# A change to a kernel

A Trainium2 kernel in raw Bass. Each change is traced through the code before it is run; then its result is given, and at the end why.

## The inputs

The reference program's inputs, by name, type and shape:

~~~text
x: float32 [8, 128, 256]
ctx_2048: float32 [8, 128, 256]
L0_attn_norm_w: float32 [256]
L0_attn_wq: float32 [2048, 256]
L0_attn_wk: float32 [2048, 256]
L0_attn_wv: float32 [2048, 256]
L0_attn_wo: float32 [256, 2048]
L0_attn_qA: float32 [16, 256]
L0_attn_qB: float32 [2048, 16]
L0_attn_kA: float32 [16, 256]
L0_attn_kB: float32 [2048, 16]
L0_attn_vA: float32 [16, 256]
L0_attn_vB: float32 [2048, 16]
L0_attn_oA: float32 [16, 2048]
L0_attn_oB: float32 [256, 16]
L0_xattn_time_decay: float32 [256]
L0_xattn_time_first: float32 [256]
L0_ffn_gate_cp: float32 [2033]
L0_ffn_up_cp: float32 [2033]
L0_ffn_down_cp: float32 [2033]
~~~

## The kernel

This version passes the check below. Parts that the changes do not touch are left out, as marked.

~~~python
from contextlib import ExitStack
import concourse.bass as bass
from concourse import mybir
F32 = mybir.dt.float32
F32R = mybir.dt.float32r
BF16 = mybir.dt.bfloat16
I32 = mybir.dt.int32
ALU = mybir.AluOpType
ACT = mybir.ActivationFunctionType
AX = mybir.AxisListType
P = 128
B, T, D = 8, 128, 256
H, DH = 16, 128
RANK = 16
WINDOW = 64
INTER = 1024
PAIRS = H // 2
GROUPS = 2
GB = B // GROUPS
GT = GB * T
DC = D // P
UNITS = PAIRS * GROUPS * 2
IB = INTER // P
CHUNK = 256
COLUMNS = D * INTER // P
RMS_EPS = 1e-6
LN_EPS = 1e-5
LORA_SCALE = 1.0 / RANK
NO_STATE = -1e38
FORGET = -2e38
MASKED = -3e38
RING = 4
BLK_Q0, BLK_K0, BLK_LV = 0, 1, 2
BLK_Q1, BLK_K1, BLK_V0 = 3, 4, 5
BLK_Q2, BLK_K2, BLK_LWO, BLK_GEN = 7, 8, 9, 10
BLK_LQK0, BLK_Q3, BLK_K3, BLK_V1, BLK_LQK1 = 13, 14, 15, 16, 18
PAIR_BLOCKS = 19
FIRST_BLOCKS = 4
BLK_Q = [BLK_Q0, BLK_Q1, BLK_Q2, BLK_Q3]
BLK_K = [BLK_K0, BLK_K1, BLK_K2, BLK_K3]
MID = {BLK_Q0: 0, BLK_K0: 1, BLK_Q1: 2, BLK_K1: 3, BLK_Q2: 4, BLK_K2: 5, BLK_GEN: 6, BLK_GEN + 1: 7,
       BLK_GEN + 2: 8, BLK_Q3: 9, BLK_K3: 10}
PAIR_MIDS = 11
CHUNKS = GROUPS * DC
FIRST_MIDS = 2
def block_at(p, k):
    if isinstance(p, int) and p == PAIRS - 1 and k > BLK_LQK0:
        k -= 1
    return FIRST_BLOCKS + PAIR_BLOCKS * p + k
def mid_at(p, k):
    return FIRST_MIDS + PAIR_MIDS * p + MID[k]
def bank_user_before(p, k):
    if k >= RING:
        return block_at(p, k - RING)
    if isinstance(p, int) and p == 0:
        return [2, 0, 1, 3][k]
    return block_at(p - 1, {0: BLK_V1, 1: BLK_V1 + 1, 2: BLK_LQK1, 3: BLK_K3}[k])
def wait_for(engine, sem, count):
    if isinstance(count, int) and count <= 0:
        return
    engine.wait_ge(sem, count)
def decoder_layer(nc, x, ctx_t, small, consts, lora_a, lora_b, w_qkv, w_o, knots, spline, piece, out):
    with ExitStack() as stack:
        def sb(name, shape, dt=F32):
            return stack.enter_context(nc.sbuf_tensor(name, shape, dt))
        def ps(name):
            return stack.enter_context(nc.psum_tensor(name, [P, 512], F32))
        def sem(name):
            return stack.enter_context(nc.semaphore(name))
# ... lines 70 to 82 left out
        lb = sb("lb", [96, 3 * D], F32R)
        w_raw = sb("w_raw", [P, 3, 512])
        wo_raw = sb("wo_raw", [P, 512])
        w_sum = sb("w_sum", [P, 2, 512])
# ... lines 87 to 128 left out
        la_raw = scan_bufs[0:96, 0:2, :].rearrange("p a n -> p (a n)")[:, 0:4 * D].rearrange("p (k n) -> p k n", k=4)
        raw_part = [w_raw[:, n, :].rearrange("p (b t) -> p b t", b=GB) for n in range(3)]
        out_gap, e_old, e_new = [q_t[0], raw_part[0]], [q_t[1], raw_part[1]], [k_t[0], raw_part[2]]
        state_gap = [v_now[1][:, 2 * n:2 * n + 2, :].rearrange("p a n -> p (a n)").rearrange("p (b t) -> p b t", b=GB)
# ... lines 133 to 146 left out
        got_ident, got_cst = sem("got_ident"), sem("got_cst")
        got_lb, got_w, got_wo = sem("got_lb"), sem("got_w"), sem("got_wo")
        got_knots, got_tab, got_second, got_v = sem("got_knots"), sem("got_tab"), sem("got_second"), sem("got_v")
        stored = sem("stored")
# ... lines 151 to 165 left out
        ot_full, ot_hi_ready, ot_ready = sem("ot_full"), sem("ot_hi_ready"), sem("ot_ready")
        wo_full, acc_added = sem("wo_full"), sem("acc_added")
        stats_step, stats_ready, ln_step, ln_inv_ready, ln_ready = (
            sem("stats_step"), sem("stats_ready"), sem("ln_step"), sem("ln_inv_ready"), sem("ln_ready"))
# ... lines 170 to 187 left out
        def weight_views(w, p, part):
            if w < 2:
                dst = fw[w][part][:, bass.ds(CHUNK * p, CHUNK)].rearrange("p (h i) -> p h i", h=DC)
                return dst, made[:, w, :].rearrange("p (i h) -> p h i", h=DC)
            per = CHUNK // IB
            dst = fw[w][part][:, :].rearrange("p (i h) -> p i h", i=IB)[:, :, bass.ds(per * p, per)]
            return dst, made[:, w, :].rearrange("p (h i) -> p i h", i=IB)
        block = stack.enter_context(nc.Block())
        @block.sync
        def _(sp):
            def three_times(dst, src):
                for n in range(3):
                    ins = sp.dma_start(dst[32 * n:32 * n + 32], src)
                    yield ins
            def load_lora_b(e):
                for ins in three_times(lb_raw, lora_b[bass.ds(e, 1), :, :].rearrange("a r n -> (a r) n")):
                    ins.then_inc(got_lb, 16)
            def load_w(p):
                sp.dma_start(w_raw[:, :, :].rearrange("p k n -> p (k n)"),
                             w_qkv[bass.ds(p, 1), :, :].rearrange("a p n -> (a p) n")).then_inc(got_w, 16)
            def load_wo(p):
                sp.dma_start(wo_raw[:, :], w_o[bass.ds(p, 1), :, :].rearrange("a p n -> (a p) n")
                             ).then_inc(got_wo, 16)
            def load_spline(p):
                sp.dma_start(knot_rows[:, :], knots[bass.ds(p, 1), :, :].rearrange("a p n -> (a p) n")
                             ).then_inc(got_knots, 16)
                for n in range(3):
                    sp.dma_start(spline_tab[32 * n:32 * n + 32, :, :].rearrange("p k n -> p (k n)"),
                                 spline[bass.ds(p, 1), :, :].rearrange("a p n -> (a p) n")).then_inc(got_tab, 16)
            def load_piece(p):
                sp.dma_start(second[:, :], piece[bass.ds(p, 1), :, :].rearrange("a p n -> (a p) n")
                             ).then_inc(got_second, 16)
# ... lines 220 to 234 left out
            with sp.Fori(0, PAIRS - 1) as i:
                sp.wait_ge(blk_free, block_at(i, BLK_LV) + 1)
                load_w(i + 1)
                sp.wait_ge(coef_made, i + 1)
                load_spline(i + 1)
                sp.wait_ge(lb_ready, i + 2)
                load_lora_b(i + 2)
                sp.wait_ge(blk_free, block_at(i, BLK_LWO) + 1)
                load_wo(i + 1)
                sp.wait_ge(blk_free, block_at(i, BLK_GEN + 2) + 1)
                load_piece(i + 1)
            out_view = out.rearrange("b t d -> t b d")
# ... lines 247 to 250 left out
        @block.tensor
        def _(pe):
            def product(dst, lhs, rhs, first, last):
                (lh, ll), (rh, rl) = lhs, rhs
                pe.matmul(dst, lh, rh, start=first, stop=False, skip_group_check=True)
                pe.matmul(dst, lh, rl, start=False, stop=False, skip_group_check=True)
                return pe.matmul(dst, ll, rh, start=False, stop=last, skip_group_check=True)
            def bank_for(p, k):
                wait_for(pe, blk_free, bank_user_before(p, k) + 1)
                return ring[k % RING]
            def lora_qk(p, hh, k):
                bank = bank_for(p, k)
                for m in range(2):
                    for dc in range(DC):
                        n = 2 * m + dc
                        mm = pe.matmul(bank[:, P * n:P * n + P], la[:, m, P * dc:P * dc + P],
                                       lb[:, P * hh:P * hh + P], start=True, stop=True)
                mm.then_inc(blk_full, 1)
            def lora_v(p):
                bank = bank_for(p, BLK_LV)
                for dc in range(DC):
                    mm = pe.matmul(bank[:, 256 * dc:256 * dc + 256], la[:, 2, P * dc:P * dc + P],
                                   lb[:, 256:512], start=True, stop=True)
                mm.then_inc(blk_full, 1)
            def lora_o(p):
                wait_for(pe, lb_ready, p + 2)
                bank = bank_for(p, BLK_LWO)
                for hh in range(2):
                    mm = pe.matmul(bank[:, 256 * hh:256 * hh + 256], lb[:, 512 + P * hh:512 + P * hh + P],
                                   la[:, 3, :], start=True, stop=True)
                mm.then_inc(blk_full, 1)
            def project(p, c, m):
                g, hh = c // 2, c % 2
                wait_for(pe, w_ready, 4 * p + 1 + hh)
                bank = bank_for(p, (BLK_Q, BLK_K)[m][c])
                cols = slice(GT * g, GT * g + GT)
                for dc in range(DC):
                    w = [wqk[hh][part][:, 2 * m + dc, :] for part in range(2)]
                    mm = product(bank[:, :], w, (xt_hi[:, dc, cols], xt_lo[:, dc, cols]), dc == 0, dc == DC - 1)
                mm.then_inc(blk_full, 1)
            def values(p, g):
                wait_for(pe, w_ready, 4 * p + 3)
                for j in range(2):
                    bank = bank_for(p, (BLK_V0, BLK_V1)[g] + j)
                    for n in range(2):
                        b = GB * g + 2 * j + n
                        for dc in range(DC):
                            xs = [t[:, dc, T * b:T * b + T] for t in (xt_hi, xt_lo)]
                            mm = product(bank[:, 256 * n:256 * n + 256], xs, [wv[part][:, dc, :] for part in range(2)],
                                         dc == 0, dc == DC - 1)
                    mm.then_inc(blk_full, 1)
            def spline_weights(p, w):
                wait_for(pe, coef_ready, p + 1)
                bank = bank_for(p, BLK_GEN + w)
                pe.matmul(bank[:, :], phi[0:96, w, :], coef_hi[:, :, :].rearrange("p a n -> p (a n)"),
                          start=True, stop=False)
                pe.matmul(bank[:, :], phi[0:96, w, :], coef_lo[:, :, :].rearrange("p a n -> p (a n)"),
                          start=False, stop=True).then_inc(blk_full, 1)
            def scores(u, par):
                wait_for(pe, q_ready, u + 1)
                wait_for(pe, k_ready, u + 1)
                wait_for(pe, masked, u)
                for b in range(GB):
                    mm = pe.matmul(s_bank[:, T * b:T * b + T], q_t[par][:, b, :], k_t[par][:, b, :],
                                   start=True, stop=True)
                mm.then_inc(scores_ready, 1)
            def turn_probs(u, par):
                wait_for(pe, prob_ready, u + 1)
                wait_for(pe, ot_ready, u)
                for b in range(GB):
                    mm = pe.transpose(to_bank[:, T * b:T * b + T], prob[par][:, b, :], ident)
                mm.then_inc(pt_full, 1)
            def probs_v(u, p, c):
                g, hh = c // 2, c % 2
                wait_for(pe, pt_ready, u + 1)
                wait_for(pe, blk_free, block_at(p, (BLK_V0, BLK_V1)[g] + 1) + 1)
                for b in range(GB):
                    mm = pe.matmul(to_bank[:, T * b:T * b + T], v_now[g][:, b, DH * hh:DH * hh + DH], pt[:, b, :],
                                   start=True, stop=True)
                mm.then_inc(ot_full, 1)
            def out_project(u, p, c):
                g, hh = c // 2, c % 2
                wait_for(pe, ot_ready, u + 1)
                if hh == 0:
                    wait_for(pe, w_ready, 4 * p + 4)
                    wait_for(pe, acc_added, 1 + 4 * p + 2 * g)
                for b in range(GB):
                    o = (ot_hi[:, b, :], ot_lo[:, b, :])
                    mm = product(wo_bank[b // 2][:, 256 * (b % 2):256 * (b % 2) + 256], o,
                                 [wo[part][:, hh, :] for part in range(2)], hh == 0 and b % 2 == 0, hh == 1)
                mm.then_inc(wo_full, 1)
            def slot(s, p, c):
                static = isinstance(s, int)
                active = not static or s < UNITS
                if active:
                    project(p, c, 0)
                    project(p, c, 1)
                if not static or 0 <= s - 1 < UNITS:
                    scores(s - 1, (c + 1) % 2)
                if not static or 0 <= s - 2 < UNITS:
                    turn_probs(s - 2, c % 2)
                if not static or 0 <= s - 3 < UNITS:
                    out_project(s - 3, p - (c < 3), (c + 1) % 4)
                if active:
                    if c == 0:
                        lora_v(p)
                    if c == 1:
                        values(p, 0)
                    if c == 2:
                        lora_o(p)
                        spline_weights(p, 0)
                        spline_weights(p, 1)
                    if c == 3:
                        values(p, 1)
                        if not static or p + 1 < PAIRS:
                            lora_qk(p, 1, BLK_LQK1)
                if not static or 0 <= s - 2 < UNITS:
                    probs_v(s - 2, p - (c < 2), (c + 2) % 4)
                if active and c == 2:
                    spline_weights(p, 2)
                    if not static or p + 1 < PAIRS:
                        lora_qk(p, 0, BLK_LQK0)
            pe.wait_ge(la_ready, 1)
            pe.wait_ge(lb_ready, 1)
            for hh in range(2):
                for m in range(2):
                    for dc in range(DC):
                        n = 2 * m + dc
                        mm = pe.matmul(ring[1 + hh][:, P * n:P * n + P], la[:, m, P * dc:P * dc + P],
                                       lb[:, P * hh:P * hh + P], start=True, stop=True)
                mm.then_inc(blk_full, 1)
            def x_to_features(g, banks, full):
                for dc in range(DC):
                    for j in range(GB):
                        b = GB * g + j
                        wait_for(pe, x_normed, b + 1)
                        mm = pe.transpose(banks[dc][:, T * j:T * j + T], acc[:, b, P * dc:P * dc + P], ident)
                    mm.then_inc(full, 1)
            pe.wait_ge(got_ident, 16)
            x_to_features(0, (ring[0], ring[3]), blk_full)
            pe.wait_ge(blk_free, 4)
            slot(0, 0, 0)
            x_to_features(1, wo_bank, xt1_full)
            pe.wait_ge(phi_cast, 1)
            slot(1, 0, 1)
            pe.wait_ge(xt1_ready, DC)
            slot(2, 0, 2)
            slot(3, 0, 3)
            with pe.Fori(1, PAIRS - 1) as pair:
                for c in range(4):
                    slot(4 * pair + c, pair, c)
            for s in range(UNITS - 4, UNITS + 2):
                slot(s, s // 4, s % 4)
            def x1_to_channels(g):
                wait_for(pe, ln_ready, GB * (g + 1))
                wait_for(pe, blk_free, block_at(PAIRS - 1, BLK_V1 + 1) + 1)
                for c in range(DC):
                    for j in range(GB):
                        mm = pe.transpose(x1_bank[g][c][:, T * j:T * j + T],
                                          x_raw[:, GB * g + j, P * c:P * c + P], ident)
                    mm.then_inc(x1t_full, 1)
            def y_to_tokens(g):
                wait_for(pe, y_ready, DC * (g + 1))
                if g == 0:
                    wait_for(pe, masked, UNITS)
                    wait_for(pe, ot_ready, UNITS)
                for j, bank in enumerate((s_bank, to_bank)):
                    for n in range(2):
                        b = 2 * j + n
                        for c in range(DC):
                            mm = pe.transpose(bank[:, 256 * n + P * c:256 * n + P * c + P], y_t[c][:, b, :], ident)
                    mm.then_inc(y_full, 1)
            def x2_to_features(g):
                wait_for(pe, ln_ready, GB * (2 + g + 1))
                for c, bank in enumerate((s_bank, to_bank)):
                    for j in range(GB):
                        mm = pe.transpose(bank[:, T * j:T * j + T], x_raw[:, GB * g + j, P * c:P * c + P], ident)
                    mm.then_inc(x2t_full, 1)
            def down(g, ib):
                n = IB * g + ib
                wait_for(pe, inner_ready, n + 1)
                if ib == 0:
                    wait_for(pe, acc_added if g == 0 else down_added, 1 + 4 * PAIRS if g == 0 else 2 * g)
                for b in range(GB):
                    a = [part[:, b, :] for part in inner_parts[n % 2]]
                    mm = product(wo_bank[b // 2][:, 256 * (b % 2):256 * (b % 2) + 256], a,
                                 [fw[2][part][:, 256 * ib:256 * ib + 256] for part in range(2)],
                                 ib == 0 and b % 2 == 0, ib == IB - 1)
                mm.then_inc(down_full, 1)
            def ffn(g, after_up, after_down):
# ... lines 441 to 461 left out
            x1_to_channels(0)
            slot(UNITS + 2, PAIRS, 2)
            y_to_tokens(0)
            x1_to_channels(1)
# ... lines 466 to 470 left out
        def _(act):
            copy = nc.scalar.activation
            def halves(p, c, m):
                k = (BLK_Q, BLK_K)[m][c]
                s = 4 * p + c
                wait_for(act, blk_full, block_at(p, k) + 1)
                wait_for(act, (q_ready, k_ready)[m], s)
                bank = ring[k % RING]
                flat = turned[m][:, :, :].rearrange("p b t -> p (b t)")
                copy(flat[0:64, :], bank[64:128, :], ACT.Copy)
                copy(flat[64:128, :], bank[0:64, :], ACT.Copy).then_inc(blk_mid, 1)
            def high_weights(n_parity, dst, free):
                wait_for(act, blk_free, free)
                copy(dst, w_sum[:, n_parity, :], ACT.Copy).then_inc(w_hi_ready, 1)
            def lora_high(e):
                wait_for(act, got_lb, 48 * (e + 1))
                copy(lb[:, :], lb_raw[:, :], ACT.Copy).then_inc(lb_hi_ready, 1)
            def flat3(t):
                return t.rearrange("p a b -> p (a b)")
            def exponentials(u, par):
                wait_for(act, max_ready, u + 1)
                wait_for(act, inv_ready, u)
                for b in range(GB):
                    ins = copy(prob[par][:, b, :], prob[par][:, b, :], ACT.Exp,
                               bias=neg_max[:, b:b + 1], scale=1.0, accum_out=row_sum[:, b:b + 1])
                ins.then_inc(exp_ready, 1)
            def first_piece(p, w):
                k = BLK_GEN + w
                wait_for(act, blk_full, block_at(p, k) + 1)
                wait_for(act, fw_ready, 3 * p - 2 + w)
                copy(made[:, w, :], ring[k % RING][:, 0:CHUNK], ACT.Copy).then_inc(blk_mid, 1)
            def high_spline(p, w):
                wait_for(act, blk_free, block_at(p, BLK_GEN + w) + 1)
                dst, src = weight_views(w, p, 0)
                copy(dst, src, ACT.Copy).then_inc(fw_hi_ready, 1)
            def high_out(u):
                wait_for(act, ot_full, u + 1)
                wait_for(act, wo_full, u)
                copy(flat3(ot_hi[:, :, :]), to_bank[:, :], ACT.Copy).then_inc(ot_hi_ready, 1)
            def slot(s, p, c):
                static = isinstance(s, int)
                active = not static or s < UNITS
                if active:
                    halves(p, c, 0)
                    halves(p, c, 1)
                if not static or 0 <= s - 2 < UNITS:
                    wait_for(act, pt_full, s - 1)
                    wait_for(act, ot_full, s - 2)
                    copy(flat3(pt[:, :, :]), to_bank[:, :], ACT.Copy).then_inc(pt_ready, 1)
                if not static or 0 <= s - 1 < UNITS:
                    exponentials(s - 1, (c + 1) % 2)
                if active and c == 0:
                    wait_for(act, blk_full, block_at(p, BLK_LV) + 1)
                    high_weights(0, flat3(wv[0][:, :, :]), block_at(p, BLK_LV) + 1)
                if active and c == 1:
                    wait_for(act, blk_full, block_at(p, BLK_LV) + 1)
                    lora_high(p + 1)
                    wait_for(act, coef_made, p + 1)
                    if not static or p > 0:
                        wait_for(act, blk_full, block_at(p, BLK_GEN + 2) + 1 - PAIR_BLOCKS)
                    copy(flat3(coef_hi[:, :, :]), flat3(coef[:, :, :]), ACT.Copy).then_inc(coef_hi_ready, 1)
                if active and c == 2:
                    first_piece(p, 0)
                    first_piece(p, 1)
                    wait_for(act, blk_full, block_at(p, BLK_LWO) + 1)
                    wait_for(act, wo_full, 4 * p)
                    high_weights(1, flat3(wo[0][:, :, :]), block_at(p, BLK_LWO) + 1)
                    first_piece(p, 2)
                if not static or 0 <= s - 2 < UNITS:
                    high_out(s - 2)
                if c == 3 and (not static or p + 1 < PAIRS):
                    wait_for(act, blk_full, block_at(p, BLK_LQK1) + 1)
                    high_weights(1, flat3(wqk[1][0][:, :, :]), block_at(p, BLK_LQK1) + 1)
                if active and c == 2:
                    for w in range(3):
                        high_spline(p, w)
                    if not static or p + 1 < PAIRS:
                        wait_for(act, blk_full, block_at(p, BLK_LQK0) + 1)
                        high_weights(0, flat3(wqk[0][0][:, :, :]), block_at(p, BLK_LQK0) + 1)
            act.dma_start(cst[:, 0:2, :], consts[:, 0:2, :]).then_inc(got_ident, 16)
            act.dma_start(sm[:, :, :], small).then_inc(got_small, 16)
# ... lines 552 to 555 left out
            def sum_squares(g):
                wait_for(act, (got_x0, got_x1)[g], 16)
                for b in range(GB * g, GB * g + GB):
                    if b:
                        act.wait_ge(squared, b)
                    copy(squares[:, :], x_raw[:, b, :], ACT.Square, accum_out=sum_sq[:, b:b + 1]).then_inc(squared, 1)
            def x_high(g, banks, full, full_before, ready):
                act.wait_ge(got_small, 16)
                for dc in range(DC):
                    act.wait_ge(full, full_before + dc + 1)
                    copy(xt_hi[:, dc, GT * g:GT * g + GT], banks[dc][:, :], ACT.Copy, scale=sm[:, 0, dc:dc + 1]
                         ).then_inc(ready, 1)
# ... lines 568 to 575 left out
            copy(decay[:, :], sm[:, 1, :], ACT.Exp).then_inc(decay_exp, 1)
            slot(0, 0, 0)
            x_high(1, wo_bank, xt1_full, 0, xt1_hi_ready)
            for s in range(1, 4):
                slot(s, 0, s)
            with act.Fori(1, PAIRS - 1) as pair:
                for c in range(4):
                    slot(4 * pair + c, pair, c)
            for s in range(UNITS - 4, UNITS + 2):
                slot(s, s // 4, s % 4)
            def copy_k(n):
                g, c = n // DC, n % DC
                wait_for(act, x1t_full, n + 1)
                wait_for(act, exts_set, 5)
                wait_for(act, out_gap_ready, n - 1)
                wait_for(act, state_gap_ready, n - 1)
                copy(k_ext[n % 2][:, :, 1:], x1_bank[g][c][:, :].rearrange("p (b t) -> p b t", b=GB), ACT.Copy
                     ).then_inc(k_copied, 1)
            def exponential(n, buf, argument, ready, scale=1.0):
                wait_for(act, argument, n + 1)
                copy(buf, buf, ACT.Exp, scale=scale).then_inc(ready, 1)
            def exp_keep(n):
                exponential(n, keep[:, :, 1:], keep_arg, keep_ready)
            def exp_add_k(n):
                wait_for(act, state_gap_ready, n + 1)
                wait_for(act, add_v_ready, n)
                wait_for(act, bb_ready, n)
                copy(add_k[:, :, 1:], state_gap[n % 2], ACT.Relu).then_inc(add_k_arg, 1)
                exponential(n, add_k[:, :, 1:], add_k_arg, add_k_ready, scale=-1.0)
            def exp_old(n):
                wait_for(act, out_gap_ready, n + 1)
                wait_for(act, den_old_ready, n - 1)
                wait_for(act, num_old_ready, n - 1)
                copy(e_old[n % 2][:, :, :], out_gap[n % 2][:, :, :], ACT.Relu).then_inc(e_old_arg, 1)
                exponential(n, e_old[n % 2][:, :, :], e_old_arg, e_old_ready, scale=-1.0)
            def exp_new(n):
                exponential(n, e_new[n % 2][:, :, :], e_new_arg, e_new_ready)
            def x2_high(g):
                for c, bank in enumerate((s_bank, to_bank)):
                    wait_for(act, x2t_full, DC * g + c + 1)
                    copy(xt_hi[:, c, GT * g:GT * g + GT], bank[:, :], ACT.Copy).then_inc(x2t_hi, 1)
            def ffn(g, between):
                def high(n):
                    wait_for(act, up_used, n + 1)
                    wait_for(act, down_full, n - 1)
                    copy(flat3(inner_parts[n % 2][0][:, :, :]), flat3(gated[n % 2][:, :, :]), ACT.Copy
                         ).then_inc(inner_hi_ready, 1)
                for ib in range(IB):
                    n = IB * g + ib
                    wait_for(act, gate_full, n + 1)
                    wait_for(act, gate_used, n - 1)
                    copy(flat3(th[n % 2]), ring[2 * (n % 2)][:, :], ACT.Tanh, scale=0.5).then_inc(tanh_ready, 1)
                    if ib:
                        high(n - 1)
                    for step, chunk in between[ib]:
                        step(chunk)
                high(IB * g + IB - 1)
            copy_k(0)
            copy_k(1)
            for n in range(DC):
                for step in (exp_keep, exp_add_k, exp_old, exp_new):
                    step(n)
            copy_k(2)
            copy_k(3)
            x2_high(0)
            ffn(0, [[(exp_keep, 2), (exp_add_k, 2), (exp_old, 2), (exp_new, 2)], [],
                    [(exp_keep, 3), (exp_add_k, 3)], [(exp_old, 3), (exp_new, 3)], [], [], [], []])
            x2_high(1)
            ffn(1, [[]] * IB)
        @block.vector
        def _(dve):
            v = nc.vector
            def flat3(t):
                return t.rearrange("p a b -> p (a b)")
            def flat(t):
                return flat3(t[:, :, :])
            def low(dst, src, high):
                return v.tensor_tensor(dst, src, high.bitcast(F32), ALU.subtract)
            def cosine(p, c, m):
                k = (BLK_Q, BLK_K)[m][c]
                wait_for(dve, blk_mid, mid_at(p, k) + 1)
                wait_for(dve, (q_ready, k_ready)[m], 4 * p + c)
                v.tensor_tensor(straight[m][:, :, :], ring[k % RING][:, :].rearrange("p (b t) -> p b t", b=GB),
                                rope_cos[m].unsqueeze(1).to_broadcast([P, GB, T]), ALU.mult).then_inc(blk_free, 1)
            def sum_weights(n, parity, k, blk, raw, got, count):
                wait_for(dve, blk_full, blk + 1)
                wait_for(dve, got, count)
                wait_for(dve, w_ready, n - 1)
                v.scalar_tensor_tensor(w_sum[:, parity, :], ring[k % RING][:, :], LORA_SCALE, raw, ALU.mult, ALU.add
                                       ).then_inc(blk_free, 1)
            def lora_low(e):
                wait_for(dve, lb_hi_ready, e + 1)
                low(lb[32:64, :], lb_raw[32:64, :], lb[32:64, :]).then_inc(lb_ready, 1)
            def add_rotated(u, p, c, m, ready):
                dst = (q_t, k_t)[m][c % 2]
                wait_for(dve, turned_ready, 2 * u + m + 1)
                wait_for(dve, blk_free, block_at(p, (BLK_Q, BLK_K)[m][c]) + 1)
                wait_for(dve, scores_ready, u - 1)
                v.tensor_tensor(dst[:, :, :], straight[m][:, :, :], turned[m][:, :, :], ALU.add).then_inc(ready, 1)
            def add_to_acc(u, p, g):
                wait_for(dve, wo_full, u + 1)
                wait_for(dve, acc_added, 1 + 4 * p)
                for j in range(2):
                    part = acc[:, GB * g + 2 * j:GB * g + 2 * j + 2, :]
                    v.tensor_tensor(flat3(part), wo_bank[j][:, :], flat3(part), ALU.add).then_inc(acc_added, 1)
            def new_values(p, g, j):
                k = (BLK_V0, BLK_V1)[g] + j
                wait_for(dve, blk_full, block_at(p, k) + 1)
                v.tensor_copy(flat3(v_now[g][:, 2 * j:2 * j + 2, :]), ring[k % RING][:, :]).then_inc(blk_free, 1)
            def second_piece(p, w):
                k = BLK_GEN + w
                wait_for(dve, blk_mid, mid_at(p, k) + 1)
                wait_for(dve, got_second, 16 * (p + 1))
                dve.sem_inc(piece_due, 1)
                v.copy_predicated(made[:, w, :], second[:, :], ring[k % RING][:, CHUNK:2 * CHUNK]
                                  ).then_inc(blk_free, 1)
            def low_spline(p, w):
                wait_for(dve, fw_hi_ready, 3 * p + w + 1)
                dst, src = weight_views(w, p, 1)
                low(dst, src, weight_views(w, p, 0)[0]).then_inc(fw_ready, 1)
            def slot(s, p, c):
                static = isinstance(s, int)
                active = not static or s < UNITS
                if active and c == 3 and (not static or s >= 4):
                    add_to_acc(s - 4, p - 1, c // 2)
                if active:
                    cosine(p, c, 0)
                if not static or 0 <= s - 1 < UNITS:
                    par = (c + 1) % 2
                    wait_for(dve, scores_ready, s)
                    wait_for(dve, pt_full, s - 2)
                    v.tensor_tensor(prob[par][:, :, :], s_bank[:, :].rearrange("p (b t) -> p b t", b=GB),
                                    cst[:, 1, :].unsqueeze(1).to_broadcast([P, GB, T]), ALU.add).then_inc(masked, 1)
                    wait_for(dve, masked, s)
                    wait_for(dve, exp_ready, s - 1)
                    v.tensor_reduce(neg_max[:, :], prob[par][:, :, :], AX.X, ALU.max, negate=True
                                    ).then_inc(max_ready, 1)
                if active:
                    cosine(p, c, 1)
                    add_rotated(s, p, c, 0, q_ready)
                    add_rotated(s, p, c, 1, k_ready)
                if static and s >= UNITS and c == 2:
                    add_to_acc(s - 3, p - 1, 1)
                if not static or 0 <= s - 1 < UNITS:
                    wait_for(dve, exp_ready, s)
                    wait_for(dve, prob_ready, s - 1)
                    v.reciprocal(row_inv[:, :], row_sum[:, :]).then_inc(inv_ready, 1)
                if active:
                    if c == 0:
                        sum_weights(4 * p + 2, 0, BLK_LV, block_at(p, BLK_LV), w_raw[:, 2, :], got_w, 16 * (p + 1))
                    if c in (1, 3):
                        new_values(p, c // 2, 0)
                        new_values(p, c // 2, 1)
                    if c == 2:
                        sum_weights(4 * p + 3, 1, BLK_LWO, block_at(p, BLK_LWO), wo_raw[:, :], got_wo, 16 * (p + 1))
                    if c == 1:
                        lora_low(p + 1)
                    if c == 2:
                        for w in range(3):
                            second_piece(p, w)
                    if c == 3 and (not static or p + 1 < PAIRS):
                        sum_weights(4 * p + 5, 1, BLK_LQK1, block_at(p, BLK_LQK1), w_raw[:, 1, :], got_w, 16 * (p + 2))
                if c == 0 and (not static or s >= 4):
                    add_to_acc(s - 3, p - 1, 0)
                if static and s == UNITS:
                    dve.wait_ge(acc_added, 1 + 4 * (PAIRS - 1) + 2)
                    norm_stats(0, 0, acc)
                if not static or 0 <= s - 2 < UNITS:
                    wait_for(dve, ot_hi_ready, s - 1)
                    low(flat(ot_lo), to_bank[:, :], flat(ot_hi)).then_inc(ot_ready, 1)
                if active and c == 2:
                    if not static or p + 1 < PAIRS:
                        sum_weights(4 * p + 4, 0, BLK_LQK0, block_at(p, BLK_LQK0), w_raw[:, 0, :], got_w,
                                    16 * (p + 2))
                    for w in range(3):
                        low_spline(p, w)
            def norm_stats(n, g, src):
                half_at = n % 2
                wait_for(dve, ln_ready, GB * (n - 1))
                for j in range(GB):
                    v.bn_stats(stats[:, half_at, j, :], src[:, GB * g + j, :]).then_inc(stats_step, 1)
                for j in range(GB):
                    wait_for(dve, stats_step, GB * n + j + 1)
                    v.bn_aggr(mean_var[:, half_at, j, :], stats[:, half_at, j, :]).then_inc(stats_ready, 1)
            def norm_apply(n, g, src):
                half_at = n % 2
                wait_for(dve, ln_inv_ready, n + 1)
                wait_for(dve, stats_ready, GB * n + GB)
                for j in range(GB):
                    b = GB * g + j
                    v.tensor_scalar(x_raw[:, b, :], src[:, b, :], mean_var[:, half_at, j, 0:1],
                                    ln_inv[:, half_at, j:j + 1], ALU.subtract, ALU.mult).then_inc(ln_ready, 1)
            def x_over_rms(g):
                wait_for(dve, rms_ready, g + 1)
                for b in range(GB * g, GB * g + GB):
                    v.tensor_scalar(acc[:, b, :], x_raw[:, b, :], rms_inv[:, b:b + 1], None, ALU.mult
                                    ).then_inc(x_normed, 1)
            def x_low(g, banks, high_ready, ready):
                dve.wait_ge(got_small, 16)
                for dc in range(DC):
                    cols = slice(GT * g, GT * g + GT)
                    dve.wait_ge(high_ready, dc + 1)
                    v.scalar_tensor_tensor(xt_lo[:, dc, cols], banks[dc][:, :], sm[:, 0, dc:dc + 1],
                                           xt_hi[:, dc, cols].bitcast(F32), ALU.mult, ALU.subtract).then_inc(ready, 1)
            lora_low(0)
            dve.wait_ge(got_ident, 16)
            sum_weights(0, 0, 1, 0, w_raw[:, 0, :], got_w, 16)
            sum_weights(1, 1, 2, 1, w_raw[:, 1, :], got_w, 16)
            x_over_rms(0)
            x_low(0, (ring[0], ring[3]), blk_mid, blk_free)
            x_over_rms(1)
            dve.wait_ge(got_cst, 16)
            slot(0, 0, 0)
            x_low(1, wo_bank, xt1_hi_ready, xt1_ready)
            slot(1, 0, 1)
            dve.wait_ge(xt1_full, DC)
            v.tensor_scalar(acc[:, :, :], x_raw[:, :, :], 2.0, None, ALU.mult).then_inc(acc_added, 1)
            slot(2, 0, 2)
            slot(3, 0, 3)
            with dve.Fori(1, PAIRS - 1) as pair:
                for c in range(4):
                    slot(4 * pair + c, pair, c)
            dve.wait_ge(decay_exp, 1)
            v.tensor_scalar(decay[:, :], decay[:, :], -1.0, None, ALU.mult).then_inc(tables_step, 1)
            for c in range(DC):
                v.memset(decay_tab[c][:, :, :], 0.0).then_inc(tables_step, 1)
            dve.wait_ge(tables_step, 1 + DC)
            for c in range(DC):
                v.tensor_scalar(decay_tab[c][:, :, :], decay_tab[c][:, :, :], decay[:, c:c + 1], None, ALU.add
                                ).then_inc(tables_step, 1)
            dve.wait_ge(tables_step, 1 + 2 * DC)
            for c in range(DC):
                v.memset(decay_tab[c][:, :, 0:1], FORGET).then_inc(tables_step, 1)
            v.memset(k_first[:, :, 0:1], NO_STATE).then_inc(exts_set, 1)
            for t in (keep, add_k, add_v):
                v.memset(t[:, :, 0:1], 0.0).then_inc(exts_set, 1)
            for s in range(UNITS - 4, UNITS + 1):
                slot(s, s // 4, s % 4)
            def scan_top(n):
                wait_for(dve, k_copied, n + 1)
                wait_for(dve, out_gap_ready, n - 1)
                wait_for(dve, state_gap_ready, n - 1)
                v.tensor_tensor_scan(flat(top[n % 2]), flat(decay_tab[n % DC]), flat(k_ext[n % 2]), NO_STATE,
                                     ALU.add, ALU.max).then_inc(top_ready, 1)
            def make_state_gap(n):
                c = n % DC
                wait_for(dve, top_ready, n + 1)
                wait_for(dve, keep_arg, n - 1)
                wait_for(dve, add_k_arg, n - 1)
                v.scalar_tensor_tensor(state_gap[n % 2], top[n % 2][:, :, 0:T], decay[:, c:c + 1],
                                       k_ext[n % 2][:, :, 1:], ALU.add, ALU.subtract).then_inc(state_gap_ready, 1)
            def make_out_gap(n):
                c = n % DC
                wait_for(dve, top_ready, n + 1)
                wait_for(dve, e_old_arg, n - 1)
                wait_for(dve, e_new_arg, n - 1)
                v.scalar_tensor_tensor(out_gap[n % 2][:, :, :], k_ext[n % 2][:, :, 1:], sm[:, 2, c:c + 1],
                                       top[n % 2][:, :, 0:T], ALU.add, ALU.subtract).then_inc(out_gap_ready, 1)
            def arg_keep(n):
                wait_for(dve, state_gap_ready, n + 1)
                wait_for(dve, aa_ready, n)
                wait_for(dve, bb_ready, n)
                v.tensor_scalar(keep[:, :, 1:], state_gap[n % 2], 0.0, None, ALU.min).then_inc(keep_arg, 1)
            def arg_new(n):
                wait_for(dve, out_gap_ready, n + 1)
                wait_for(dve, new_v_ready, n - 1)
                wait_for(dve, den_ready, n - 1)
                v.tensor_scalar(e_new[n % 2][:, :, :], out_gap[n % 2][:, :, :], 0.0, None, ALU.min
                                ).then_inc(e_new_arg, 1)
            def scan_bb(n):
                wait_for(dve, keep_ready, n + 1)
                wait_for(dve, add_k_ready, n + 1)
                wait_for(dve, den_old_ready, n)
                v.tensor_tensor_scan(flat(bb), flat(keep), flat(add_k), 0.0, ALU.mult, ALU.add).then_inc(bb_ready, 1)
            def scan_aa(n):
                wait_for(dve, keep_ready, n + 1)
                wait_for(dve, add_v_ready, n + 1)
                wait_for(dve, num_old_ready, n)
                v.tensor_tensor_scan(flat(aa), flat(keep), flat(add_v), 0.0, ALU.mult, ALU.add).then_inc(aa_ready, 1)
            def invert_den(n):
                wait_for(dve, den_ready, n + 1)
                wait_for(dve, y_ready, n)
                v.reciprocal(den_inv[:, :, :], den[:, :, :]).then_inc(den_inv_ready, 1)
            def add_den(n):
                wait_for(dve, den_old_ready, n + 1)
                wait_for(dve, e_new_ready, n + 1)
                v.tensor_tensor(den[:, :, :], den[:, :, :], e_new[n % 2][:, :, :], ALU.add).then_inc(den_ready, 1)
            def add_num(n):
                wait_for(dve, num_old_ready, n + 1)
                wait_for(dve, new_v_ready, n + 1)
                v.tensor_tensor(num[:, :, :], num[:, :, :], new_v[:, :, :], ALU.add).then_inc(num_ready, 1)
            def make_y(n):
                g, c = n // DC, n % DC
                wait_for(dve, num_ready, n + 1)
                wait_for(dve, den_inv_ready, n + 1)
                wait_for(dve, y_full, 2 * g)
                v.tensor_tensor(y_t[c][:, :, :], num[:, :, :], den_inv[:, :, :], ALU.mult).then_inc(y_ready, 1)
            def add_y(g):
                for j, bank in enumerate((s_bank, to_bank)):
                    part = flat3(x_raw[:, GB * g + 2 * j:GB * g + 2 * j + 2, :])
                    wait_for(dve, y_full, 2 * g + j + 1)
                    v.tensor_tensor(part, bank[:, :], part, ALU.add).then_inc(y_added, 1)
                dve.wait_ge(y_added, 2 * g + 2)
            def x2_low(g):
                for c, bank in enumerate((s_bank, to_bank)):
                    cols = slice(GT * g, GT * g + GT)
                    wait_for(dve, x2t_hi, DC * g + c + 1)
                    low(xt_lo[:, c, cols], bank[:, :], xt_hi[:, c, cols]).then_inc(x2t_ready, 1)
# ... lines 884 to 896 left out
            def second_stats(g):
                norm_stats(2 + g, g, x_raw)
            def second_apply(g):
                norm_apply(2 + g, g, x_raw)
            def add_down(g):
                wait_for(dve, down_full, IB * (g + 1))
                for j in range(2):
                    part = flat3(x_raw[:, GB * g + 2 * j:GB * g + 2 * j + 2, :])
                    v.scalar_tensor_tensor(part, wo_bank[j][:, :], 0.5, part, ALU.mult, ALU.add
                                           ).then_inc(down_added, 1)
                dve.wait_ge(down_added, 2 * g + 2)
            norm_apply(0, 0, acc)
            dve.wait_ge(w_ready, 4 * PAIRS)
            v.memset(k_second[:, :, 0:1], NO_STATE).then_inc(exts_set, 1)
            slot(UNITS + 1, PAIRS, 1)
            dve.wait_ge(tables_step, 1 + 3 * DC)
            dve.wait_ge(exts_set, 5)
            dve.wait_ge(got_v, 16)
            dve.wait_ge(ot_full, UNITS)
            dve.wait_ge(ln_ready, GB)
            scan_top(0)
# ... lines 918 to 921 left out
            scan_top(1)
            slot(UNITS + 2, PAIRS, 2)
            scan_bb(0)
            scan_aa(0)
# ... lines 926 to 937 left out
            make_y(1)
            dve.wait_ge(acc_added, 1 + 4 * PAIRS)
            norm_stats(1, 1, acc)
            add_y(0)
# ... lines 942 to 963 left out
        def _(pool):
            gp = nc.gpsimd
            def flat3(t):
                return t.rearrange("p a b -> p (a b)")
            def sine(p, c, m):
                s = 4 * p + c
                wait_for(pool, blk_mid, mid_at(p, (BLK_Q, BLK_K)[m][c]) + 1)
                gp.tensor_tensor(turned[m][:, :, :], turned[m][:, :, :],
                                 rope_sin[m].unsqueeze(1).to_broadcast([P, GB, T]), ALU.mult).then_inc(turned_ready, 1)
            def low_weights(n, parity, dst, high):
                wait_for(pool, w_hi_ready, n + 1)
                gp.tensor_tensor(dst, w_sum[:, parity, :], high.bitcast(F32), ALU.subtract).then_inc(w_ready, 1)
            def slot(s, p, c):
                static = isinstance(s, int)
                active = not static or s < UNITS
                if active and c == 0 and (not static or p > 0):
                    low_weights(4 * p + 1, 1, flat3(wqk[1][1][:, :, :]), flat3(wqk[1][0][:, :, :]))
                if c == 3 and (not static or p + 1 < PAIRS):
                    low_weights(4 * p + 4, 0, flat3(wqk[0][1][:, :, :]), flat3(wqk[0][0][:, :, :]))
                if active:
                    sine(p, c, 0)
                    sine(p, c, 1)
                if active and c == 1:
                    wait_for(pool, got_knots, 16 * (p + 1))
                    wait_for(pool, got_tab, 48 * (p + 1))
                    wait_for(pool, coef_ready, p)
                    gp.tensor_tensor(coef[:, :, :], spline_tab[:, :, :],
                                     knot_rows[:, :].unsqueeze(1).to_broadcast([96, 2, CHUNK]), ALU.mult
                                     ).then_inc(coef_made, 1)
                if not static or 0 <= s - 1 < UNITS:
                    par = (c + 1) % 2
                    wait_for(pool, inv_ready, s)
                    gp.tensor_tensor(prob[par][:, :, :], prob[par][:, :, :],
                                     row_inv[:, :].unsqueeze(2).to_broadcast([P, GB, T]), ALU.mult
                                     ).then_inc(prob_ready, 1)
                if active and c == 0:
                    low_weights(4 * p + 2, 0, flat3(wv[1][:, :, :]), flat3(wv[0][:, :, :]))
                if active and c == 1:
                    wait_for(pool, coef_hi_ready, p + 1)
                    gp.tensor_tensor(flat3(coef_lo[:, :, :]), flat3(coef[:, :, :]),
                                     flat3(coef_hi[:, :, :]).bitcast(F32), ALU.subtract).then_inc(coef_ready, 1)
                if active and c == 2:
                    low_weights(4 * p + 3, 1, flat3(wo[1][:, :, :]), flat3(wo[0][:, :, :]))
            gp.memset(half[:, :], -0.5).then_inc(half_set, 1)
            pool.wait_ge(half_set, 1)
            def rms_inverse(g):
                cols = slice(GB * g, GB * g + GB)
                pool.wait_ge(squared, GB * (g + 1))
                gp.tensor_scalar(mean_sq[:, cols], sum_sq[:, cols], 1.0 / D, RMS_EPS, ALU.mult, ALU.add
                                 ).then_inc(rms_step, 1)
                pool.wait_ge(rms_step, g + 1)
                gp.tensor_tensor(rms_inv[:, cols], mean_sq[:, cols], half[:, cols], ALU.pow).then_inc(rms_ready, 1)
# ... lines 1016 to 1024 left out
            for s in range(4):
                slot(s, 0, s)
            with pool.Fori(1, PAIRS - 1) as pair:
                for c in range(4):
                    slot(4 * pair + c, pair, c)
            for s in range(UNITS - 4, UNITS + 3):
                slot(s, s // 4, s % 4)
            def norm_inverse(n):
                half_at = n % 2
                wait_for(pool, stats_ready, GB * (n + 1))
                wait_for(pool, ln_ready, GB * (n - 1))
                gp.tensor_scalar(var_eps[:, half_at, :], mean_var[:, half_at, :, 1], LN_EPS, None, ALU.add
                                 ).then_inc(ln_step, 1)
                wait_for(pool, ln_step, n + 1)
                gp.tensor_tensor(ln_inv[:, half_at, :], var_eps[:, half_at, :], half[:, 0:GB], ALU.pow
                                 ).then_inc(ln_inv_ready, 1)
            def v_part(n):
                g, c = n // DC, n % DC
                return v_t[:, c, GT * g:GT * g + GT].rearrange("p (b t) -> p b t", b=GB)
            def make_add_v(n):
                wait_for(pool, add_k_ready, n + 1)
                wait_for(pool, aa_ready, n)
                gp.tensor_tensor(add_v[:, :, 1:], add_k[:, :, 1:], v_part(n), ALU.mult).then_inc(add_v_ready, 1)
            def old_den(n):
                wait_for(pool, bb_ready, n + 1)
                wait_for(pool, e_old_ready, n + 1)
                wait_for(pool, den_inv_ready, n)
                gp.tensor_tensor(den[:, :, :], e_old[n % 2][:, :, :], bb[:, :, 0:T], ALU.mult
                                 ).then_inc(den_old_ready, 1)
            def old_num(n):
                wait_for(pool, aa_ready, n + 1)
                wait_for(pool, e_old_ready, n + 1)
                wait_for(pool, y_ready, n)
                gp.tensor_tensor(num[:, :, :], e_old[n % 2][:, :, :], aa[:, :, 0:T], ALU.mult
                                 ).then_inc(num_old_ready, 1)
            def make_new_v(n):
                wait_for(pool, e_new_ready, n + 1)
                wait_for(pool, num_ready, n)
                gp.tensor_tensor(new_v[:, :, :], e_new[n % 2][:, :, :], v_part(n), ALU.mult).then_inc(new_v_ready, 1)
            def add_den(n):
                wait_for(pool, den_old_ready, n + 1)
                wait_for(pool, e_new_ready, n + 1)
                gp.tensor_tensor(den[:, :, :], den[:, :, :], e_new[n % 2][:, :, :], ALU.add).then_inc(den_ready, 1)
            def add_num(n):
                wait_for(pool, num_old_ready, n + 1)
                wait_for(pool, new_v_ready, n + 1)
                gp.tensor_tensor(num[:, :, :], num[:, :, :], new_v[:, :, :], ALU.add).then_inc(num_ready, 1)
            def make_y(n):
                g, c = n // DC, n % DC
                wait_for(pool, num_ready, n + 1)
                wait_for(pool, den_inv_ready, n + 1)
                wait_for(pool, y_full, 2 * g)
                gp.tensor_tensor(y_t[c][:, :, :], num[:, :, :], den_inv[:, :, :], ALU.mult).then_inc(y_ready, 1)
            def ffn(g, between):
                for ib in range(IB):
                    n = IB * g + ib
                    for step, chunk in between[ib]:
                        step(chunk)
                    wait_for(pool, inner_hi_ready, n + 1)
                    hi, lo = inner_parts[n % 2]
                    gp.tensor_tensor(lo[:, :, :], gated[n % 2][:, :, :], hi[:, :, :].bitcast(F32), ALU.subtract
                                     ).then_inc(inner_ready, 1)
# ... lines 1087 to 1106 left out
def spline_tables():
    import numpy as np
    knots_n = max(16, int(INTER * D / 128.9))
    t = np.linspace(0.0, knots_n - 1.0, D * INTER, dtype=np.float64)
    interval = np.clip(np.floor(t).astype(np.int64), 0, knots_n - 2).reshape(COLUMNS, P)
# ... lines 1112 to 1195 left out
def kernel(**inputs):
# ... lines 1197 to 1202 left out
    for name, a in lay_out(inputs).items():
        a = _np.ascontiguousarray(a)
        arrays[f"in_{name}_dram"] = a
        args.append(nc.dram_tensor(f"in_{name}_dram", a.shape, _mybir.dt.from_np(a.dtype), kind="ExternalInput").ap())
    args.append(nc.dram_tensor("out_0_dram", (B, T, D), F32, kind="ExternalOutput").ap())
# ... lines 1208 to 1211 left out
~~~

## The check

Each version is built for the chip and then run in the instruction-level simulator with its race detector on. The run must end, and the outputs must be finite and agree with the reference within bounds. A version can fail by a data race, a semaphore race, a deadlock, NaN or inf, wrong values, a read of memory that it has not written, or a refusal by the build. The simulator fills memory that was never written with NaN and refuses most reads of bytes that still belong to an earlier tile.

## Change 1, to the kernel above

~~~diff
--- before.py
+++ after.py
@@ -333,7 +333,8 @@
                 wait_for(pe, ot_ready, u + 1)
                 if hh == 0:
                     wait_for(pe, w_ready, 4 * p + 4)
-                    wait_for(pe, acc_added, 1 + 4 * p + 2 * g)
+                    if not (isinstance(u, int) and u == 0):
+                        wait_for(pe, acc_added, 1 + 4 * p + 2 * g)
                 for b in range(GB):
                     o = (ot_hi[:, b, :], ot_lo[:, b, :])
                     mm = product(wo_bank[b // 2][:, 256 * (b % 2):256 * (b % 2) + 256], o,
@@ -696,8 +697,6 @@
             def slot(s, p, c):
                 static = isinstance(s, int)
                 active = not static or s < UNITS
-                if active and c == 3 and (not static or s >= 4):
-                    add_to_acc(s - 4, p - 1, c // 2)
                 if active:
                     cosine(p, c, 0)
                 if not static or 0 <= s - 1 < UNITS:
@@ -714,8 +713,6 @@
                     cosine(p, c, 1)
                     add_rotated(s, p, c, 0, q_ready)
                     add_rotated(s, p, c, 1, k_ready)
-                if static and s >= UNITS and c == 2:
-                    add_to_acc(s - 3, p - 1, 1)
                 if not static or 0 <= s - 1 < UNITS:
                     wait_for(dve, exp_ready, s)
                     wait_for(dve, prob_ready, s - 1)
@@ -743,10 +740,11 @@
                 if not static or 0 <= s - 2 < UNITS:
                     wait_for(dve, ot_hi_ready, s - 1)
                     low(flat(ot_lo), to_bank[:, :], flat(ot_hi)).then_inc(ot_ready, 1)
+                if active and c == 2 and (not static or p + 1 < PAIRS):
+                    sum_weights(4 * p + 4, 0, BLK_LQK0, block_at(p, BLK_LQK0), w_raw[:, 0, :], got_w, 16 * (p + 2))
+                if c == 2 and (not static or s >= 4):
+                    add_to_acc(s - 3, p - 1, 1)
                 if active and c == 2:
-                    if not static or p + 1 < PAIRS:
-                        sum_weights(4 * p + 4, 0, BLK_LQK0, block_at(p, BLK_LQK0), w_raw[:, 0, :], got_w,
-                                    16 * (p + 2))
                     for w in range(3):
                         low_spline(p, w)
             def norm_stats(n, g, src):
@@ -788,10 +786,10 @@
             slot(0, 0, 0)
             x_low(1, wo_bank, xt1_hi_ready, xt1_ready)
             slot(1, 0, 1)
+            slot(2, 0, 2)
+            slot(3, 0, 3)
             dve.wait_ge(xt1_full, DC)
             v.tensor_scalar(acc[:, :, :], x_raw[:, :, :], 2.0, None, ALU.mult).then_inc(acc_added, 1)
-            slot(2, 0, 2)
-            slot(3, 0, 3)
             with dve.Fori(1, PAIRS - 1) as pair:
                 for c in range(4):
                     slot(4 * pair + c, pair, c)
~~~

### Trace

1. The hunks, in diff order.
 - PE `out_project`: the `acc_added` wait is skipped when `u` is the int 0 (`wo_bank`).
 - DVE `slot`: the c == 3 `add_to_acc(s - 4, p - 1, c // 2)` goes.
 - DVE `slot`: the `s >= UNITS`, c == 2 `add_to_acc(s - 3, p - 1, 1)` goes.
 - DVE `slot` end: `sum_weights` for `BLK_LQK0` gets its own `if`; `add_to_acc(s - 3, p - 1, 1)` at c == 2, s >= 4 sits between it and `low_spline`.
 - DVE prologue: `acc = 2 * x_raw` (first `acc_added`) moves from before `slot(2, 0, 2)` to after `slot(3, 0, 3)`.

2. Skipped wait. PE `slot(3, 0, 3)` calls `out_project(0, 0, 0)` with a Python int, so the skip applies; inside `Fori`, `u` is no int. Does `out_project(0)` then overwrite `wo_bank` while the x transposes in it are still being read? The readers are ACT `x_high(1, wo_bank, ...)` and DVE `x_low(1, wo_bank, xt1_hi_ready, xt1_ready)`. `x_low` waits for each `xt1_hi_ready`, and PE has `pe.wait_ge(xt1_ready, DC)` before `slot(2, 0, 2)`. Both readers have finished. The first product starts with `start=True`, so old contents do not matter.

3. Did that wait carry any other ordering? `out_project(0)` still waits `ot_ready` >= 1, from DVE slot 2's `low`, later in the DVE stream than the old multiply. The `w_ready` wait of 4 remains.

4. Why the skip matters: DVE slot 3 `low` needs `ot_hi_ready` 2, hence `ot_full` 2, from `probs_v(1)` in PE slot 3, behind `out_project(0)`. The multiply now follows that slot, so a wait for 1 there would have closed a cycle. With the skip, PE passes. `out_project(1)` has hh = 1 and no such wait.

5. First `acc_added` wait left: `out_project(2)` in PE slot 5 wants 1 + 0 + 2 = 3. DVE: multiply gives 1; slot 4 (c == 0) runs `add_to_acc(1, 0, 0)`, which needs `wo_full` 2 from PE slot 4, and gives 3. Its reads of `wo_bank` precede PE's overwrite.

6. Moved add, pair = 1, s = 6: `add_to_acc(3, 0, 1)` waits `wo_full` 4 and `acc_added` 1. Can it block something PE needs first? `out_project(3)` is in PE slot 6, before `lora_o`, the spline blocks and `probs_v(4)`; it needs `ot_ready` 4, from DVE slot 5. Just before the new add, DVE's `low` waits `ot_hi_ready` 5, hence `ot_full` 5 from `probs_v(4)`, later on PE than `out_project(3)`. The Trainium skill's TensorE page says matmuls complete in program order, so `wo_full` is already 4. The add does not stall; `low_spline` follows as before.

7. Next counts: the add takes `acc_added` to 5. PE slot 7, `out_project(4)`, wants 1 + 4 + 0 = 5. DVE slot 8 `add_to_acc(5, 1, 0)` waits 5 and makes 7; `out_project(6)` in slot 9 wants 7. Pair 6 middle: slot 26 adds u = 23, reaching 25.

8. Tail. s = 28: u = 25, count 27. s = 30: u = 27, p - 1 = 6, waits 25, count 29; the old add at s = 31 did the same unit, so nothing is added twice. s = 32: u = 29, waits 29, count 31, and `norm_stats(0, 0, acc)` waits 31. s = 34: c == 2, `add_to_acc(31, 7, 1)`, count 33 = 1 + 4 * PAIRS, the value `down` and DVE await. At s = 34 the other branches are inactive, so the later position changes nothing.

9. Prologue: s = 2 fails `s >= 4`, so no add meets an uninitialised `acc`. The multiply still waits `xt1_full` DC, after PE's last transposes out of `acc`; slots 2 and 3 touch neither `acc` nor `x_raw`. The first add waits `acc_added` 1, which covers the DVE page's warning that the DRAIN after every DVE op does not make a same-engine read-after-write safe. Each later add of a half waits a count including its previous write.

10. `sum_weights` for `BLK_LQK0`: condition and arguments are identical, before `low_spline`. Only DVE increments `acc_added` in the printed lines, so no semaphore mix appears. The partly omitted `ffn` is unread.

11. The riskiest access is `out_project(0)` writing `wo_bank` without its old wait; `pe.wait_ge(xt1_ready, DC)` closes it. The moved add is covered by `wo_full` and the preceding `ot_hi_ready`. No fault was found, so the forecast is a pass.

Verdict before the run: it passes the check (chance of passing: 93 in 100).

### Result

The version passed the check.

## Why change 1 passed

A near version deadlocked:

~~~text
DeadlockException: Deadlock detected!
simulate(): machine quiescent with 32 timeline(s) still parked — deadlock:
  core 0 I-1704: parked on SemWait { wait: SyncWait { sync_type: semaphore, id: 149, ant_name: Some("ot_full"), wait_mode: sem_ge_imm, wait_value: Some(2), wait_reg: None }, receive_overhead_ns: 4 }
  core 0 I-2346: parked on SemWait { wait: SyncWait { sync_type: semaphore, id: 125, ant_name: Some("blk_full"), wait_mode: sem_ge_imm, wait_value: Some(21), wait_reg: None }, receive_overhead_ns: 7 }
[cut]
~~~

From that version to this one:

~~~diff
--- before.py
+++ after.py
@@ -334,5 +334,6 @@
                 if hh == 0:
                     wait_for(pe, w_ready, 4 * p + 4)
-                    wait_for(pe, acc_added, 1 + 4 * p + 2 * g)
+                    if not (isinstance(u, int) and u == 0):
+                        wait_for(pe, acc_added, 1 + 4 * p + 2 * g)
                 for b in range(GB):
                     o = (ot_hi[:, b, :], ot_lo[:, b, :])
~~~

The easiest place to break was `out_project` for unit 0. The multiply that gives the first `acc_added` stands after DVE `slot(3, 0, 3)`, while PE runs `out_project(0)` inside its own slot 3. The near version still waits there for 1 + 4·0 + 2·0 = 1.

That closes a cycle. PE stops before `values(p, 1)` and `probs_v(1)`. DVE slot 3 reaches `new_values(p, c // 2, 0)`, which wants `block_at(0, BLK_V1)` + 1 = 4 + 16 + 1 = 21. That matches the parked `blk_full` 21, so I-2346 is likely this wait. ACT `high_out(1)` wants `ot_full` 2, likely I-1704. DVE therefore never reaches the multiply. The message prints no `acc_added` wait in its uncut part; that link comes from the code.

`if not (isinstance(u, int) and u == 0):` removes only this wait. Dropping it is sound because unit 0 is the first product into `wo_bank`. The bank's earlier readers are ACT `x_high` and DVE `x_low`; `x_low` follows `xt1_hi_ready`, and PE has `pe.wait_ge(xt1_ready, DC)` before slot 2.

The rule, from the code: a PE wait must not depend on a DVE line that sits behind DVE waits on later PE work. The simulator pass does not settle a chip run, which is not run.

The trace in hindsight. Steps 2 and 4 decided it: step 2 closes the overwrite of `wo_bank`, and step 4 names the cycle that a kept wait would make. Step 4 names the `low` wait (`ot_hi_ready` 2, through `ot_full` 2); DVE stops earlier in that slot, at `blk_full` 21 in `new_values`, with the same PE line behind both. The recounted `acc_added` values 3, 5, 7, 25, 27, 29, 31 and 33 agree with the code. The pass settles, for the simulator, the doubts over the skipped wait and over a stall at the moved add. Step 10 left `ffn` unread, so its word on `acc_added` covers printed lines only.

To carry over. When a producer is moved later in one engine's stream, check each wait on its semaphore for work that the moved line now stands behind. Before dropping such a wait for the first trip, check that another wait covers the buffer's earlier readers.
